# A change to a kernel

A Trainium2 kernel in raw Bass. Each change is traced through the code before it is run; then its result is given, and at the end why.

## The inputs

From the reference program:

~~~python
kernel_name = 'mk_xattn_ffn_d2_seqx_r4_5405a5'
~~~

The reference program's inputs, by name, type and shape:

~~~text
x: float32 [16, 100, 512]
ctx_512: float32 [16, 361, 128]
L0_xattn_Wq: float32 [2048, 512]
L0_xattn_w_kc_q: float32 [16, 128, 384]
L0_xattn_w_kc_kv: float32 [16, 128, 128]
L0_xattn_W_qr: float32 [16, 384, 64]
L0_xattn_W_kr: float32 [16, 128, 64]
L0_xattn_Wo: float32 [512, 2048]
L0_ffn_w_gate_up: float32 [4096, 512]
L0_ffn_w_proj: float32 [512, 2048]
L1_xattn_Wq: float32 [512, 512]
L1_xattn_Wkv_expand: float32 [1024, 128]
L1_xattn_Wout: float32 [512, 512]
L1_ffn_gate_weight: float32 [32, 512]
L1_ffn_gate_up_proj: float32 [32, 384, 512]
L1_ffn_down_proj: float32 [32, 512, 192]
L1_ffn_layer_alpha: float32 []
~~~

## The kernel

This version passes the check below. Parts that the changes do not touch are left out, as marked.

~~~python
from contextlib import ExitStack
import numpy as np
import concourse.bass as bass
from concourse import mybir
ALU = mybir.AluOpType
ACT = mybir.ActivationFunctionType
AX = mybir.AxisListType.X
F32 = mybir.dt.float32
F16 = mybir.dt.float16
BF16 = mybir.dt.bfloat16
P = 128
BATCH, SEQ, DIM = 16, 100, 512
TOK = BATCH * SEQ
KT = DIM // P
CB = 4
CH = CB * SEQ
NCH = BATCH // CB
KEYS, DC = 361, 128
KEYT = [128, 128, KEYS - 256]
HEADS, HK, DCQ, RD = 16, 128, 384, 64
# ... lines 21 to 23 left out
QG = 64
HD = DIM // HEADS
NEXP, INTER, TOPK, TAU = 32, 192, 8, 0.05
PAIRS = NEXP // 2
LN_EPS = 1e-5
RMS_EPS = float(np.finfo(np.float32).eps)
MASKED = -1e30
class Steps:
    def __init__(self, core, name, per=1, depth=0):
        self.sem, self.per, self.depth = core.sem(name), per, depth
    def start(self, engine):
        engine.sem_inc(self.sem, self.per * self.depth)
    def after(self, n, part=None):
        return n * self.per + self.depth * self.per + (self.per if part is None else part)
    def room(self, n):
        return n * self.per + self.per
class Slots:
    def __init__(self, core, name, slots, per, depth=0):
        self.of = [Steps(core, f"{name}{p}", per, depth) for p in range(slots)]
    def start(self, engine):
        for s in self.of:
            s.start(engine)
    def __getitem__(self, p):
        return self.of[p]
class Core:
    def __init__(self, nc, whole):
        self.nc, self.whole = nc, whole
    def sem(self, name):
        return self.whole.enter_context(self.nc.semaphore(name))
    def sb(self, ctx, name, shape, dt):
# ... lines 54 to 99 stand in the diff
        kv = core.sb(ctx, "kv_stage", [P, 2, 3, DC], F32)
# ... lines 101 to 214 stand in the diff
        kckv = core.sb(ctx, "kckv", [P, 2, DC], F32)
# ... lines 216 to 373 stand in the diff
    HP = HEADS // 2
    STEPS = CB * GROUPS
    TURNS = HP + 3 * STEPS + KT
    qr_sum, qr_hi = Steps(core, "qr_sum"), Steps(core, "qr_hi")
    qp_sum, qp_hi, qp_lo = Steps(core, "qp_sum"), Steps(core, "qp_hi"), Steps(core, "qp_lo")
    t_free = Steps(core, "turn_bank_taken", depth=2)
    kv_in = Slots(core, "kv_parts_in", 2, per=16)
    scored = Steps(core, "scored")
    peak = Steps(core, "score_peak")
    powered = Steps(core, "exp_done", per=2, depth=2)
    inverse, weighed = Steps(core, "denominator_inverse"), Steps(core, "probs_normal")
    p_turned, p_hi = Steps(core, "probs_turned", per=3), Steps(core, "probs_hi", per=3)
    pv, ctx_hi, ctx_lo = Steps(core, "pv_sum", depth=2 * GROUPS), Steps(core, "ctx_hi"), Steps(core, "ctx_lo", depth=1)
    o_sum, o_copied, o_turned = Steps(core, "o_sum"), Steps(core, "o_copied", depth=2), Steps(core, "o_turned")
    with ExitStack() as ctx:
# ... lines 389 to 394 left out
        small = core.sb(ctx, "sm0", [SEQ, 3, 3, 4], F32)
# ... lines 396 to 401 left out
        with nc.Block() as block:
            @block.sync
            def _(sp):
                with sp.Fori(0, BATCH // 2) as i:
                    for p in range(2):
# ... lines 407 to 409 left out
                        sp.dma_start(kvp[:, p].rearrange("p q j d -> p (q j d)"), core.kv_parts[b]
                                     ).then_inc(kv_in[p].sem, 16)
            @block.tensor
            def _(pe):
# ... lines 414 to 436 left out
                def scores(c, s, e):
                    bi, g = divmod(s, GROUPS)
                    if e == 0:
                        pe.wait_ge(kv_in[bi % 2].sem, kv_in[bi % 2].after(c * (CB // 2) + bi // 2))
# ... lines 441 to 449 left out
                def turn(c, s, u):
# ... lines 451 to 623 left out
def ternary_weights(core, w_dram):
    nc = core.nc
    D = 3
    w_in = Slots(core, "tern_in", D, per=16)
    rounded, spread = Steps(core, "tern_rounded", per=3, depth=D), Steps(core, "tern_spread")
    scaled, masked, made = Steps(core, "tern_scale"), Steps(core, "tern_mask"), Steps(core, "tern_magnitude", per=2)
    stepped, final = Steps(core, "tern_step"), Steps(core, "tern_final", depth=D)
    with ExitStack() as ctx:
# ... lines 632 to 638 left out
        ps = core.banks(ctx, "tern_ps", D)
        with nc.Block() as block:
            @block.sync
            def _(sp):
                with sp.Fori(0, UNITS // D) as i:
                    for p in range(D):
                        sp.wait_ge(rounded.sem, rounded.room(i * D + p))
                        sp.dma_start(w[:, p, :], w_dram[i * D + p]).then_inc(w_in[p].sem, 16)
# ... lines 647 to 658 left out
            def _(pe):
                with pe.Fori(0, UNITS // D) as i:
                    for p in range(D):
                        n = i * D + p
                        pe.wait_ge(rounded.sem, rounded.after(n, 2))
                        nc.tensor.matmul(ps[p][:, :], core.gsum[:, :], a[:, p, :], start=True, stop=True
                                         ).then_inc(spread.sem, 1)
# ... lines 666 to 719 left out
    made, lo = Steps(core, "hidden_product", depth=2), Steps(core, "hidden_lo", depth=2)
    summed, squared = Steps(core, "square_sum"), Steps(core, "squared", depth=2)
    sq_turned, inv = Steps(core, "square_rows"), Steps(core, "inverse_rms", per=6)
    rooted, sq_free = Steps(core, "rms_rooted"), Steps(core, "squares_free", depth=1)
# ... lines 724 to 733 left out
        g_ps = core.banks(ctx, "gate_ps", 2)
# ... lines 735 to 797 left out
                def high(c, t):
                    act.wait_ge(made.sem, made.after(c * HT + t))
                    nc.scalar.activation(hh[:, 0, t, :], hf[:, t % 2, :], ACT.Copy).then_inc(act_hi.sem, 1)
# ... lines 801 to 844 left out
                def low(c, t):
                    dve.wait_ge(act_hi.sem, act_hi.after(c * HT + t))
                    nc.vector.tensor_tensor(hh[:, 1, t, :], hf[:, t % 2, :], hh[:, 0, t, :], ALU.subtract
                                            ).then_inc(lo.sem, 1)
                def inverse(c):
                    k = [0]
                    def done(ins):
                        k[0] += 1
                        ins.then_inc(inv.sem, 1)
                        dve.wait_ge(inv.sem, inv.after(c, k[0]))
# ... lines 855 to 884 left out
    w_in, w_hi, w_lo = core.sem("w1_in"), core.sem("w1_hi"), core.sem("w1_lo")
# ... lines 886 to 891 left out
    turned, p_hi = Steps(core, "turned1", per=4), Steps(core, "p1_hi", per=4)
# ... lines 893 to 898 left out
        wq = core.sb(ctx, "w1_q", [P, 2, KT, DIM], F16)
        wo = core.sb(ctx, "w1_o", [P, 2, KT, DIM], F16)
        wkv = core.sb(ctx, "w1_kv", [P, 2, 2, DIM], F16)
        lat = core.sb(ctx, "lat", [P, 2, 2, CH], F16)
# ... lines 903 to 1057 left out
            def _(pool):
                with pool.Fori(0, NCH) as c:
                    for bi in range(CB):
                        pool.wait_ge(inverse.sem, inverse.after(c * CB + bi))
                        nc.gpsimd.tensor_tensor(pr[:, bi % 3], pr[:, bi % 3],
                                                sm[:, bi % 3, 2, :].unsqueeze(2).to_broadcast([SEQ, HEADS, SEQ]),
                                                ALU.mult).then_inc(weighed.sem, 1)
# ... lines 1065 to 1123 left out
    top, cut, turned, copied = core.sem("route_top"), core.sem("route_cut"), core.sem("route_turned"), core.sem("route_copied")
# ... lines 1125 to 1133 left out
        mx, den, total, best, empty, pick, first, norm = (per_tok[:, k, :] for k in range(8))
        cT = core.sb(ctx, "combine_T", [NEXP, TOK], F32)
        ps = core.banks(ctx, "logit_ps", 1)[0]
# ... lines 1137 to 1143 left out
            def _(sp):
                sp.dma_start(gf[:, :, :], t["gateT"].rearrange("(k p) e -> p k e", p=P)).then_inc(in_, 16)
                sp.dma_start(alpha[:, :], t["alpha"].to_broadcast([SEQ, 1])).then_inc(in_, 16)
                sp.wait_ge(copied, NCH)
                sp.dma_start(core.combine, cT[:, :]).then_inc(done_dma, 16)
                sp.wait_ge(done_dma, 16)
# ... lines 1150 to 1178 left out
                def done(ins):
                    n[0] += 1
                    ins.then_inc(chain, 1)
                    dve.wait_ge(chain, n[0])
# ... lines 1183 to 1228 left out
def experts(core, t):
    nc = core.nc
    SL, BODY = PAIRS * NCH, 2 * NCH
    w_in, c_in = Steps(core, "expert_in", per=32), Slots(core, "combine_in", 2, per=64)
# ... lines 1233 to 1235 left out
    made, h_hi, h_lo = Steps(core, "h2", depth=2), Steps(core, "h2_hi", depth=2), Steps(core, "h2_lo", depth=2)
    down, added = Steps(core, "down2", per=KT, depth=1), Steps(core, "added2", per=2, depth=1)
    cleared = core.sem("acc_cleared")
    with ExitStack() as ctx:
# ... lines 1240 to 1247 left out
        g_ps = core.banks(ctx, "g2_ps", 2)
# ... lines 1249 to 1262 left out
        with nc.Block() as block:
# ... lines 1264 to 1321 left out
            def _(act):
# ... lines 1323 to 1328 left out
                def high(i, l, u):
                    n, b = slot(i, l) * 3 + u, (l * 3 + u) % 2
                    act.wait_ge(made.sem, made.after(n))
                    nc.scalar.activation(hh[:, l % 2, 0, u, :], hf[:, b, :], ACT.Copy).then_inc(h_hi.sem, 1)
# ... lines 1333 to 1380 left out
            def _(dve):
# ... lines 1382 to 1384 left out
                def split_lo(q, wp, k, n):
                    f = slice(k * P, (k + 1) * P)
                    dve.wait_ge(w_hi.sem, w_hi.after(q, 2 * k + 1))
                    nc.vector.scalar_tensor_tensor(wg[:, wp, 1, k, :], stage_gu[:, k, :], W2, wg[:, wp, 0, k, :],
                                                   ALU.mult, ALU.subtract).then_inc(w_lo.sem, 1)
                    dve.wait_ge(w_hi.sem, w_hi.after(q, 2 * k + 2))
                    nc.vector.scalar_tensor_tensor(wd[:, wp, 1, :, f], stage_d[:, :, f], W2, wd[:, wp, 0, :, f],
                                                   ALU.mult, ALU.subtract).then_inc(w_lo.sem, 1)
                def product(i, l, u):
# ... lines 1394 to 1397 left out
                    nc.vector.scalar_tensor_tensor(hf[:, b, :], sg[:, b, :], 1.0 / W2, u_ps[b][:, 0:CH],
                                                   ALU.mult, ALU.mult).then_inc(made.sem, 1)
                def low(i, l, u):
                    n, b = slot(i, l) * 3 + u, (l * 3 + u) % 2
                    dve.wait_ge(h_hi.sem, h_hi.after(n))
                    nc.vector.tensor_tensor(hh[:, l % 2, 1, u, :], hf[:, b, :], hh[:, l % 2, 0, u, :], ALU.subtract
                                            ).then_inc(h_lo.sem, 1)
                def add(i, l):
                    ch = l % NCH
                    for m in range(0, KT, 2):
                        dve.wait_ge(down.sem, down.after(slot(i, l), m + 2))
                        acc = core.accT[:, m:m + 2, ch * CH:(ch + 1) * CH]
                        nc.vector.tensor_tensor(acc, d_ps[:, m:m + 2, 0:CH], acc, ALU.add).then_inc(added.sem, 1)
# ... lines 1411 to 1431 left out
def finish(core, out):
    nc = core.nc
    copied, turned = Steps(core, "end_copied"), Steps(core, "end_turned", depth=2)
# ... lines 1435 to 1437 left out
    with ExitStack() as ctx:
        cols = core.sb(ctx, "end_cols", [P, 2, KT, SEQ], F32)
        ps = core.banks(ctx, "end_ps", 2)
        with nc.Block() as block:
            @block.scalar
            def _(act):
                with act.Fori(0, BATCH // 2) as i:
                    for p in range(2):
                        b = i * 2 + p
                        act.wait_ge(turned.sem, turned.room(b))
                        nc.scalar.activation(cols[:, p], core.accT[:, :, bass.ds(b * SEQ, SEQ)], ACT.Copy
                                             ).then_inc(copied.sem, 1)
            @block.tensor
            def _(pe):
                turned.start(pe)
                with pe.Fori(0, BATCH // 2) as i:
                    for p in range(2):
# ... lines 1455 to 1460 left out
                        last.then_inc(turned.sem, 1)
            @block.vector
            def _(dve):
                added.start(dve)
                with dve.Fori(0, BATCH // 2) as i:
                    for p in range(2):
                        b = i * 2 + p
                        dve.wait_ge(turned.sem, turned.after(b))
# ... lines 1469 to 1480 left out
def rope_tables():
# ... lines 1482 to 1484 left out
    sin, cos = (np.repeat(fn(f), 2, axis=-1).astype(np.float32) for fn in (np.sin, np.cos))
# ... lines 1486 to 1488 left out
def build(nc, t, out):
    with ExitStack() as whole:
        core = Core(nc, whole)
        core.kv_parts = nc.dram_tensor("kv_parts", [BATCH, P, 4 * 3 * DC], F16, kind="Internal").ap()
        core.lat_parts = nc.dram_tensor("lat_parts", [P, 2, TOK], F16, kind="Internal").ap()
        core.combine = nc.dram_tensor("combine", [NEXP, TOK], F32, kind="Internal").ap()
        core.x_rows = core.sb(whole, "x_rows", [SEQ, BATCH, DIM], F32)
        core.hT_hi = core.sb(whole, "hT_hi", [P, KT, TOK], F16)
        core.hT_lo = core.sb(whole, "hT_lo", [P, KT, TOK], F16)
        core.ident = core.sb(whole, "ident", [P, P], F32)
        core.ident_b = core.sb(whole, "ident_b", [P, P], BF16)
        core.gsum = core.sb(whole, "gsum", [P, P], BF16)
# ... lines 1501 to 1510 stand in the diff
            core.N_hi = core.sb(layer, "N_hi", [P, HEADS, DIM], F16)
# ... lines 1512 to 1518 stand in the diff
            core.wt = core.sb(layer, "wt", [P, UNITS, DIM], BF16)
            ternary_weights(core, t["tern"])
            ffn0(core)
        layer_norm(core, "ln2")
        attention1(core, t)
        layer_norm(core, "ln3")
        core.accT = core.sb(whole, "accT", [P, KT, TOK], F32)
        route(core, t)
        experts(core, t)
        finish(core, out)
def laid_out(i):
    f = {k: np.asarray(v) for k, v in i.items()}
    cos, sin = rope_tables()
# ... lines 1532 to 1561 left out
~~~

## The check

Each version is built for the chip and then run in the instruction-level simulator with its race detector on. The run must end, and the outputs must be finite and agree with the reference within bounds. A version can fail by a data race, a semaphore race, a deadlock, NaN or inf, wrong values, a read of memory that it has not written, or a refusal by the build. The simulator fills memory that was never written with NaN and refuses most reads of bytes that still belong to an earlier tile.

## Change 1, to the kernel above

~~~diff
--- before.py
+++ after.py
@@ -54,46 +54,146 @@
         return ctx.enter_context(self.nc.sbuf_tensor(name, shape, dt))
     def banks(self, ctx, name, n, dt=F32):
         return [ctx.enter_context(self.nc.psum_tensor(f"{name}{i}", [P, 512], dt)) for i in range(n)]
-def constants(core, tabs):
+def constants(core, pool):
+    nc, made = core.nc, core.made
+    n = [0]
+    def alone(ins):
+        n[0] += 1
+        ins.then_inc(made, 1)
+        pool.wait_ge(made, n[0])
+    def identity():
+        alone(nc.gpsimd.memset(core.ident[:, :], 0.0))
+        alone(nc.gpsimd.affine_select(out=core.ident[:, :], in_=core.ident[:, :], compare_op=ALU.not_equal,
+                                      fill=1.0, base=0, pattern=[[-1, P]], channel_multiplier=1))
+        assert n[0] == IDENT_MADE
+    def others():
+        alone(nc.gpsimd.memset(core.unseen[:, :, :], 0.0))
+        alone(nc.gpsimd.memset(core.ones[:, :], 1.0))
+        alone(nc.gpsimd.memset(core.gsum[:, :], 0.0))
+        for e in range(NEXP):
+            alone(nc.gpsimd.memset(core.descend[:, e:e + 1], float(NEXP - e)))
+        alone(nc.gpsimd.affine_select(out=core.unseen[:, :, :], in_=core.unseen[:, :, :], compare_op=ALU.is_ge,
+                                      fill=1.0, base=0, pattern=[[0, 4], [-1, SEQ]], channel_multiplier=1))
+        alone(nc.gpsimd.tensor_scalar(core.causal[:, :, :], core.unseen[:, :, :], MASKED, None, ALU.mult))
+        for g in range(P // QG):
+            alone(nc.gpsimd.memset(core.gsum[g * QG:(g + 1) * QG, g * QG:(g + 1) * QG], 1.0))
+        alone(nc.gpsimd.tensor_copy(core.ident_b[:, :], core.ident[:, :]))
+    return identity, others
+IDENT_MADE = 2
+C_SCALE, KR_SCALE, N_SCALE = 256.0, 16.0, 16.0
+QR_DOWN = 16.0
+QP_DOWN = C_SCALE / QR_DOWN * KR_SCALE
+class LayerNorm:
+    def __init__(self, core, ctx, tag, group, banks=2):
+        self.core, self.group, self.nb = core, group, banks
+        self.stat, self.small = Steps(core, f"{tag}_stats", per=group), Steps(core, f"{tag}_small", per=12)
+        self.rooted, self.normed = Steps(core, f"{tag}_rooted"), Steps(core, f"{tag}_normed")
+        self.turned, self.hi = Steps(core, f"{tag}_turned", depth=2), Steps(core, f"{tag}_hi")
+        self.lo = Steps(core, f"{tag}_lo", depth=banks)
+        self.st = core.sb(ctx, f"{tag}_st", [SEQ, group, 6], F32)
+        self.t = core.sb(ctx, f"{tag}_t", [SEQ, 10, group], F32)
+        self.h = core.sb(ctx, f"{tag}_h", [SEQ, 2, DIM], F32)
+        self.ps = core.banks(ctx, f"{tag}_ps", banks)
+    def cols(self, ap, b):
+        return ap[:, :, bass.ds(b * SEQ, SEQ)]
+    def sums(self, p):
+        return self.ps[p % self.nb][:, 0:KT * SEQ].rearrange("p (k s) -> p k s", k=KT)
+    def statistics(self, dve, g):
+        nc, st = self.core.nc, self.st
+        mean_sum, diff, m2, mean, d2, var, std, r0, q, rstd = (self.t[:, k, :] for k in range(10))
+        steps = [0]
+        def done(ins):
+            steps[0] += 1
+            ins.then_inc(self.small.sem, 1)
+            dve.wait_ge(self.small.sem, self.small.after(g, steps[0]))
+        for j in range(self.group):
+            row = self.core.x_rows[:, bass.ds(g * self.group + j, 1), :].rearrange("p b f -> p (b f)")
+            nc.vector.bn_stats(st[:, j, :], row).then_inc(self.stat.sem, 1)
+        dve.wait_ge(self.stat.sem, self.stat.after(g))
+        done(nc.vector.tensor_tensor(mean_sum, st[:, :, 1], st[:, :, 4], ALU.add))
+        done(nc.vector.tensor_tensor(diff, st[:, :, 1], st[:, :, 4], ALU.subtract))
+        done(nc.vector.tensor_tensor(m2, st[:, :, 2], st[:, :, 5], ALU.add))
+        done(nc.vector.tensor_scalar(mean, mean_sum, 0.5, None, ALU.mult))
+        done(nc.vector.tensor_tensor(d2, diff, diff, ALU.mult))
+        done(nc.vector.scalar_tensor_tensor(var, d2, DIM / 4.0, m2, ALU.mult, ALU.add))
+        done(nc.vector.tensor_scalar(var, var, 1.0 / DIM, LN_EPS, ALU.mult, ALU.add))
+        dve.wait_ge(self.rooted.sem, self.rooted.after(g))
+        done(nc.vector.reciprocal(r0, std))
+        done(nc.vector.tensor_tensor(q, r0, r0, ALU.mult))
+        done(nc.vector.tensor_tensor(q, q, var, ALU.mult))
+        done(nc.vector.tensor_scalar(q, q, -0.5, 1.5, ALU.mult, ALU.add))
+        done(nc.vector.tensor_tensor(rstd, r0, q, ALU.mult))
+    def root(self, act, g):
+        act.wait_ge(self.small.sem, self.small.after(g, 7))
+        self.core.nc.scalar.activation(self.t[:, 6, :], self.t[:, 5, :], ACT.Sqrt).then_inc(self.rooted.sem, 1)
+    def norm(self, dve, b, p, j):
+        dve.wait_ge(self.turned.sem, self.turned.room(b))
+        row = self.core.x_rows[:, bass.ds(b, 1), :].rearrange("p b f -> p (b f)")
+        self.core.nc.vector.tensor_scalar(self.h[:, p, :], row, self.t[:, 3, bass.ds(j, 1)],
+                                          self.t[:, 9, bass.ds(j, 1)], ALU.subtract, ALU.mult
+                                          ).then_inc(self.normed.sem, 1)
+    def turn(self, pe, b, p):
+        pe.wait_ge(self.normed.sem, self.normed.after(b))
+        pe.wait_ge(self.lo.sem, self.lo.room(b))
+        for k in range(KT):
+            last = self.core.nc.tensor.transpose(self.ps[p % self.nb][:, k * SEQ:(k + 1) * SEQ],
+                                                 self.h[:, p, k * P:(k + 1) * P], self.core.ident[0:SEQ, 0:SEQ])
+        last.then_inc(self.turned.sem, 1)
+    def high(self, act, b, p):
+        act.wait_ge(self.turned.sem, self.turned.after(b))
+        self.core.nc.scalar.activation(self.cols(self.core.hT_hi, b), self.sums(p), ACT.Copy).then_inc(self.hi.sem, 1)
+    def low(self, dve, b, p):
+        dve.wait_ge(self.hi.sem, self.hi.after(b))
+        self.core.nc.vector.tensor_tensor(self.cols(self.core.hT_lo, b), self.sums(p), self.cols(self.core.hT_hi, b),
+                                          ALU.subtract).then_inc(self.lo.sem, 1)
+    def start_pe(self, pe):
+        self.turned.start(pe)
+    def start_dve(self, dve):
+        self.lo.start(dve)
+def layer_norm(core, tag):
+    with ExitStack() as ctx:
+        ln = LayerNorm(core, ctx, tag, BATCH)
+        with core.nc.Block() as block:
+            @block.vector
+            def _(dve):
+                ln.start_dve(dve)
+                ln.statistics(dve, 0)
+                ln.norm(dve, 0, 0, 0)
+                with dve.Fori(0, BATCH // 2 - 1) as i:
+                    ln.norm(dve, i * 2 + 1, 1, i * 2 + 1)
+                    ln.low(dve, i * 2, 0)
+                    ln.norm(dve, i * 2 + 2, 0, i * 2 + 2)
+                    ln.low(dve, i * 2 + 1, 1)
+                ln.norm(dve, BATCH - 1, 1, BATCH - 1)
+                ln.low(dve, BATCH - 2, 0)
+                ln.low(dve, BATCH - 1, 1)
+            @block.tensor
+            def _(pe):
+                ln.start_pe(pe)
+                with pe.Fori(0, BATCH // 2) as i:
+                    for p in range(2):
+                        ln.turn(pe, i * 2 + p, p)
+            @block.scalar
+            def _(act):
+                ln.root(act, 0)
+                with act.Fori(0, BATCH // 2) as i:
+                    for p in range(2):
+                        ln.high(act, i * 2 + p, p)
+def prepare(core, w):
     nc = core.nc
-    made, loaded = core.sem("const_made"), core.sem("x_loaded")
-    with nc.Block() as block:
-        @block.sync
-        def _(sp):
-            sp.dma_start(core.x_rows[:, :, :], tabs["x"].rearrange("b s d -> s b d")).then_inc(loaded, 16)
-            sp.wait_ge(loaded, 16)
-        @block.gpsimd
-        def _(pool):
-            n = [0]
-            def alone(ins):
-                n[0] += 1
-                ins.then_inc(made, 1)
-                pool.wait_ge(made, n[0])
-            alone(nc.gpsimd.memset(core.ident[:, :], 0.0))
-            alone(nc.gpsimd.memset(core.unseen[:, :, :], 0.0))
-            alone(nc.gpsimd.memset(core.ones[:, :], 1.0))
-            alone(nc.gpsimd.memset(core.gsum[:, :], 0.0))
-            for e in range(NEXP):
-                alone(nc.gpsimd.memset(core.descend[:, e:e + 1], float(NEXP - e)))
-            alone(nc.gpsimd.affine_select(out=core.ident[:, :], in_=core.ident[:, :], compare_op=ALU.not_equal,
-                                          fill=1.0, base=0, pattern=[[-1, P]], channel_multiplier=1))
-            alone(nc.gpsimd.affine_select(out=core.unseen[:, :, :], in_=core.unseen[:, :, :], compare_op=ALU.is_ge,
-                                          fill=1.0, base=0, pattern=[[0, 4], [-1, SEQ]], channel_multiplier=1))
-            alone(nc.gpsimd.tensor_scalar(core.causal[:, :, :], core.unseen[:, :, :], MASKED, None, ALU.mult))
-            for g in range(P // QG):
-                alone(nc.gpsimd.memset(core.gsum[g * QG:(g + 1) * QG, g * QG:(g + 1) * QG], 1.0))
-            alone(nc.gpsimd.tensor_copy(core.ident_b[:, :], core.ident[:, :]))
-def prepare_context(core, ctx_dram, rope_cos, rope_sin):
-    nc = core.nc
-    tab_in, clear = core.sem("rope_tables_in"), core.sem("kv_pad_clear")
+    assert BATCH == HEADS
+    DQT = DCQ // P
+    x_in, tab_in, clear, kr_in = (core.sem(n) for n in ("x_in", "rope_tables_in", "kv_pad_clear", "kr_in"))
+    kr_hi, kr_lo = core.sem("kr_hi_done"), core.sem("kr_lo_done")
     kv_in = Slots(core, "kv_in", 2, per=32)
-    prod = Steps(core, "rope_products", per=3, depth=2)
-    roped = Steps(core, "kv_roped")
-    lat_turned = Steps(core, "latent_turned", depth=2)
-    turned = Steps(core, "kv_turned", depth=2)
-    hi = Steps(core, "kv_hi", per=3)
-    lo = Steps(core, "kv_lo", per=3, depth=2)
+    prod, roped = Steps(core, "rope_products", per=3, depth=2), Steps(core, "kv_roped")
+    lat_turned, turned = Steps(core, "latent_turned", depth=2), Steps(core, "kv_turned", depth=2)
+    hi, lo = Steps(core, "kv_hi", per=3), Steps(core, "kv_lo", per=3, depth=2)
     saved = Slots(core, "kv_saved", 2, per=32, depth=1)
+    w_in = Slots(core, "head_weights_in", 2, per=80)
+    g_sum, g_copied = Steps(core, "g_sum"), Steps(core, "g_copied")
+    n_sum, c_sum = Steps(core, "n_sum", depth=2), Steps(core, "c_sum", depth=2)
+    f_hi, f_lo = Steps(core, "fuse_hi", per=2), Steps(core, "fuse_lo", per=2, depth=2)
     with ExitStack() as ctx:
         cos = core.sb(ctx, "rope_cos", [P, 3, DC], F32)
         sin = core.sb(ctx, "rope_sin", [P, 3, DC], F32)
@@ -101,114 +201,8 @@
         a = core.sb(ctx, "rope_a", [P, 2, 3, DC], F32)
         s = core.sb(ctx, "rope_s", [P, 2, 3, DC], F32)
         r = core.sb(ctx, "kv_rope", [P, 2, 3, DC], F32)
-        cols = core.banks(ctx, "kv_cols_ps", 2)
-        lat = core.banks(ctx, "lat_ps", 2)
         parts = core.sb(ctx, "kv_parts_sb", [P, 2, 4, 3, DC], F16)
         lat_parts = core.sb(ctx, "lat_parts_sb", [P, 2, 2, SEQ], F16)
-        def sums(p):
-            return cols[p][:, 0:3 * P].rearrange("p (j d) -> p j d", j=3)
-        with nc.Block() as block:
-            @block.sync
-            def _(sp):
-                saved.start(sp)
-                sp.dma_start(cos[:, :, :], rope_cos.rearrange("(j p) d -> p j d", p=P)).then_inc(tab_in, 16)
-                sp.dma_start(sin[:, :, :], rope_sin.rearrange("(j p) d -> p j d", p=P)).then_inc(tab_in, 16)
-                sp.wait_ge(clear, 1)
-                def load(b, p):
-                    sp.wait_ge(lat_turned.sem, lat_turned.room(b))
-                    sp.wait_ge(prod.sem, prod.room(b))
-                    sp.dma_start(kv[:, p, 0:2, :], ctx_dram[b, 0:2 * P, :].rearrange("(j p) d -> p j d", p=P)
-                                 ).then_inc(kv_in[p].sem, 16)
-                    sp.dma_start(kv[0:KEYT[2], p, 2, :], ctx_dram[b, 2 * P:KEYS, :]).then_inc(kv_in[p].sem, 16)
-                def save(b, p):
-                    sp.wait_ge(lo.sem, lo.after(b))
-                    sp.dma_start(core.kv_parts[b], parts[:, p].rearrange("p q j d -> p (q j d)")
-                                 ).then_inc(saved[p].sem, 16)
-                    sp.dma_start(core.lat_parts[:, :, bass.ds(b * SEQ, SEQ)], lat_parts[:, p]).then_inc(saved[p].sem, 16)
-                load(0, 0)
-                load(1, 1)
-                with sp.Fori(0, BATCH // 2 - 1) as i:
-                    for p in range(2):
-                        save(i * 2 + p, p)
-                        load(i * 2 + p + 2, p)
-                save(BATCH - 2, 0)
-                save(BATCH - 1, 1)
-                for p in range(2):
-                    sp.wait_ge(saved[p].sem, saved[p].after(BATCH // 2 - 1))
-            @block.gpsimd
-            def _(pool):
-                nc.gpsimd.memset(kv[:, :, 2, :], 0.0).then_inc(clear, 1)
-                prod.start(pool)
-                pool.wait_ge(tab_in, 32)
-                h = DC // 2
-                with pool.Fori(0, BATCH // 2) as i:
-                    for p in range(2):
-                        b = i * 2 + p
-                        pool.wait_ge(kv_in[p].sem, kv_in[p].after(i))
-                        nc.gpsimd.tensor_tensor(a[:, p], kv[:, p], cos[:, :, :], ALU.mult).then_inc(prod.sem, 1)
-                        nc.gpsimd.tensor_tensor(s[:, p, :, 0:h], kv[:, p, :, h:DC], sin[:, :, 0:h],
-                                                ALU.mult).then_inc(prod.sem, 1)
-                        nc.gpsimd.tensor_tensor(s[:, p, :, h:DC], kv[:, p, :, 0:h], sin[:, :, h:DC],
-                                                ALU.mult).then_inc(prod.sem, 1)
-                        pool.wait_ge(prod.sem, prod.after(b))
-                        pool.wait_ge(turned.sem, turned.room(b))
-                        pool.wait_ge(lo.sem, lo.room(b))
-                        nc.gpsimd.tensor_tensor(r[:, p], a[:, p], s[:, p], ALU.add).then_inc(roped.sem, 1)
-                        pool.wait_ge(roped.sem, roped.after(b))
-            @block.tensor
-            def _(pe):
-                lat_turned.start(pe)
-                turned.start(pe)
-                with pe.Fori(0, BATCH // 2) as i:
-                    for p in range(2):
-                        b = i * 2 + p
-                        pe.wait_ge(kv_in[p].sem, kv_in[p].after(i))
-                        pe.wait_ge(lo.sem, lo.room(b))
-                        nc.tensor.transpose(lat[p][:, 0:SEQ], kv[0:SEQ, p, 0, :], core.ident[0:SEQ, 0:SEQ]
-                                            ).then_inc(lat_turned.sem, 1)
-                        pe.wait_ge(roped.sem, roped.after(b))
-                        for j in range(3):
-                            last = nc.tensor.transpose(cols[p][:, j * P:(j + 1) * P], r[:, p, j, :], core.ident[:, :])
-                        last.then_inc(turned.sem, 1)
-            @block.scalar
-            def _(act):
-                with act.Fori(0, BATCH // 2) as i:
-                    for p in range(2):
-                        b = i * 2 + p
-                        act.wait_ge(lat_turned.sem, lat_turned.after(b))
-                        act.wait_ge(saved[p].sem, saved[p].room(i))
-                        nc.scalar.activation(lat_parts[:, p, 0, :], lat[p][:, 0:SEQ], ACT.Copy).then_inc(hi.sem, 1)
-                        act.wait_ge(roped.sem, roped.after(b))
-                        nc.scalar.activation(parts[:, p, 0], r[:, p], ACT.Copy).then_inc(hi.sem, 1)
-                        act.wait_ge(turned.sem, turned.after(b))
-                        nc.scalar.activation(parts[:, p, 2], sums(p), ACT.Copy).then_inc(hi.sem, 1)
-            @block.vector
-            def _(dve):
-                lo.start(dve)
-                with dve.Fori(0, BATCH // 2) as i:
-                    for p in range(2):
-                        b = i * 2 + p
-                        dve.wait_ge(hi.sem, hi.after(b, 1))
-                        nc.vector.tensor_tensor(lat_parts[:, p, 1, :], lat[p][:, 0:SEQ], lat_parts[:, p, 0, :],
-                                                ALU.subtract).then_inc(lo.sem, 1)
-                        dve.wait_ge(hi.sem, hi.after(b, 2))
-                        nc.vector.tensor_tensor(parts[:, p, 1], r[:, p], parts[:, p, 0], ALU.subtract
-                                                ).then_inc(lo.sem, 1)
-                        dve.wait_ge(hi.sem, hi.after(b, 3))
-                        nc.vector.tensor_tensor(parts[:, p, 3], sums(p), parts[:, p, 2], ALU.subtract
-                                                ).then_inc(lo.sem, 1)
-C_SCALE, KR_SCALE, N_SCALE = 256.0, 16.0, 16.0
-QR_DOWN = 16.0
-QP_DOWN = C_SCALE / QR_DOWN * KR_SCALE
-def fuse_weights(core, w):
-    nc = core.nc
-    w_in, kr_in = Slots(core, "head_weights_in", 2, per=80), core.sem("kr_in")
-    g_sum, g_copied = Steps(core, "g_sum"), Steps(core, "g_copied")
-    n_sum, c_sum = Steps(core, "n_sum", depth=2), Steps(core, "c_sum", depth=2)
-    hi, lo = Steps(core, "fuse_hi", per=2), Steps(core, "fuse_lo", per=2, depth=2)
-    kr_hi, kr_lo = core.sem("kr_hi_done"), core.sem("kr_lo_done")
-    DQT = DCQ // P
-    with ExitStack() as ctx:
         kcq = core.sb(ctx, "kcq", [P, 2, DQT, HK], F32)
         wqr = core.sb(ctx, "wqr", [P, 2, DQT, RD], F32)
         wq = core.sb(ctx, "wq", [P, 2, DIM], F32)
@@ -216,158 +210,191 @@
         wo = core.sb(ctx, "wo", [P, 2, DIM], F32)
         g = core.sb(ctx, "g", [P, 2, RD], F32)
         kr = core.sb(ctx, "kr", [P, HEADS // 2, DC], F32)
-        g_ps = core.banks(ctx, "g_ps", 2)
-        c_ps = core.banks(ctx, "c_ps", 2)
+        ln = LayerNorm(core, ctx, "ln0", BATCH)
+        kv_ps = core.banks(ctx, "kv_cols_ps", 2)
+        gc_ps = core.banks(ctx, "gc_ps", 2)
         n_ps = core.banks(ctx, "n_ps", 2)
+        def key_cols(p):
+            return kv_ps[p][:, 0:3 * P].rearrange("p (j d) -> p j d", j=3)
+        def lat_cols(p):
+            return kv_ps[p][:, 3 * P:3 * P + SEQ]
         def c_sums(p):
-            return c_ps[p][:, 0:KT * RD].rearrange("p (t r) -> p t r", t=KT)
+            return gc_ps[p][:, 0:KT * RD].rearrange("p (t r) -> p t r", t=KT)
+        def g_sums(p):
+            return gc_ps[p][:, KT * RD:KT * RD + RD]
         with nc.Block() as block:
             @block.sync
             def _(sp):
+                def load_context(b, p):
+                    sp.wait_ge(lat_turned.sem, lat_turned.room(b))
+                    sp.wait_ge(prod.sem, prod.room(b))
+                    sp.dma_start(kv[:, p, 0:2, :], w["ctx"][b, 0:2 * P, :].rearrange("(j p) d -> p j d", p=P)
+                                 ).then_inc(kv_in[p].sem, 16)
+                    sp.dma_start(kv[0:KEYT[2], p, 2, :], w["ctx"][b, 2 * P:KEYS, :]).then_inc(kv_in[p].sem, 16)
+                def save_context(b, p):
+                    sp.wait_ge(lo.sem, lo.after(b))
+                    sp.dma_start(core.kv_parts[b], parts[:, p].rearrange("p q j d -> p (q j d)")
+                                 ).then_inc(saved[p].sem, 16)
+                    sp.dma_start(core.lat_parts[:, :, bass.ds(b * SEQ, SEQ)], lat_parts[:, p]).then_inc(saved[p].sem, 16)
+                def load_head(h, p):
+                    sp.wait_ge(n_sum.sem, n_sum.room(h))
+                    sp.wait_ge(c_sum.sem, c_sum.room(h))
+                    sp.dma_start(kcq[:, p], w["kcqT"][h].rearrange("(j p) k -> p j k", p=P)).then_inc(w_in[p].sem, 16)
+                    sp.dma_start(wqr[:, p], w["W_qr"][h].rearrange("(j p) r -> p j r", p=P)).then_inc(w_in[p].sem, 16)
+                    sp.dma_start(wq[:, p], w["Wq"][h]).then_inc(w_in[p].sem, 16)
+                    sp.dma_start(kckv[:, p], w["kckv"][h]).then_inc(w_in[p].sem, 16)
+                    sp.dma_start(wo[:, p], w["WoT"][h]).then_inc(w_in[p].sem, 16)
+                saved.start(sp)
+                sp.wait_ge(clear, 1)
+                load_context(0, 0)
+                sp.dma_start(cos[:, :, :], w["cos"].rearrange("(j p) d -> p j d", p=P)).then_inc(tab_in, 16)
+                sp.dma_start(sin[:, :, :], w["sin"].rearrange("(j p) d -> p j d", p=P)).then_inc(tab_in, 16)
+                load_head(0, 0)
+                sp.dma_start(core.x_rows[:, :, :], w["x"].rearrange("b s d -> s b d")).then_inc(x_in, 16)
+                load_context(1, 1)
+                load_head(1, 1)
                 sp.dma_start(kr[:, :, :], w["krT"]).then_inc(kr_in, 16)
-                with sp.Fori(0, HEADS // 2) as i:
+                with sp.Fori(0, BATCH // 2 - 1) as i:
                     for p in range(2):
-                        h = i * 2 + p
-                        sp.wait_ge(n_sum.sem, n_sum.room(h))
-                        sp.wait_ge(c_sum.sem, c_sum.room(h))
-                        sp.dma_start(kcq[:, p], w["kcqT"][h].rearrange("(j p) k -> p j k", p=P)).then_inc(w_in[p].sem, 16)
-                        sp.dma_start(wqr[:, p], w["W_qr"][h].rearrange("(j p) r -> p j r", p=P)).then_inc(w_in[p].sem, 16)
-                        sp.dma_start(wq[:, p], w["Wq"][h]).then_inc(w_in[p].sem, 16)
-                        sp.dma_start(kckv[:, p], w["kckv"][h]).then_inc(w_in[p].sem, 16)
-                        sp.dma_start(wo[:, p], w["WoT"][h]).then_inc(w_in[p].sem, 16)
+                        b = i * 2 + p
+                        save_context(b, p)
+                        load_context(b + 2, p)
+                        load_head(b + 2, p)
+                save_context(BATCH - 2, 0)
+                save_context(BATCH - 1, 1)
+                for p in range(2):
+                    sp.wait_ge(saved[p].sem, saved[p].after(BATCH // 2 - 1))
+            @block.gpsimd
+            def _(pool):
+                identity, others = constants(core, pool)
+                nc.gpsimd.memset(kv[:, :, 2, :], 0.0).then_inc(clear, 1)
+                pool.wait_ge(clear, 1)
+                identity()
+                prod.start(pool)
+                pool.wait_ge(tab_in, 32)
+                half = DC // 2
+                with pool.Fori(0, BATCH // 2) as i:
+                    for p in range(2):
+                        b = i * 2 + p
+                        pool.wait_ge(kv_in[p].sem, kv_in[p].after(i))
+                        nc.gpsimd.tensor_tensor(a[:, p], kv[:, p], cos[:, :, :], ALU.mult).then_inc(prod.sem, 1)
+                        nc.gpsimd.tensor_tensor(s[:, p, :, 0:half], kv[:, p, :, half:DC], sin[:, :, 0:half],
+                                                ALU.mult).then_inc(prod.sem, 1)
+                        nc.gpsimd.tensor_tensor(s[:, p, :, half:DC], kv[:, p, :, 0:half], sin[:, :, half:DC],
+                                                ALU.mult).then_inc(prod.sem, 1)
+                        pool.wait_ge(prod.sem, prod.after(b))
+                        pool.wait_ge(turned.sem, turned.room(b))
+                        pool.wait_ge(lo.sem, lo.room(b))
+                        nc.gpsimd.tensor_tensor(r[:, p], a[:, p], s[:, p], ALU.add).then_inc(roped.sem, 1)
+                        pool.wait_ge(roped.sem, roped.after(b))
+                others()
             @block.tensor
             def _(pe):
-                n_sum.start(pe)
-                c_sum.start(pe)
-                with pe.Fori(0, HEADS // 2) as i:
+                def turn_latent(i, b, p):
+                    pe.wait_ge(kv_in[p].sem, kv_in[p].after(i))
+                    pe.wait_ge(lo.sem, lo.room(b))
+                    nc.tensor.transpose(lat_cols(p), kv[0:SEQ, p, 0, :], core.ident[0:SEQ, 0:SEQ]
+                                        ).then_inc(lat_turned.sem, 1)
+                def turn_keys(b, p):
+                    pe.wait_ge(roped.sem, roped.after(b))
+                    for j in range(3):
+                        last = nc.tensor.transpose(kv_ps[p][:, j * P:(j + 1) * P], r[:, p, j, :], core.ident[:, :])
+                    last.then_inc(turned.sem, 1)
+                def inner(i, h, p):
+                    pe.wait_ge(w_in[p].sem, w_in[p].after(i))
+                    pe.wait_ge(f_lo.sem, f_lo.room(h))
+                    for j in range(DQT):
+                        last = nc.tensor.matmul(g_sums(p), kcq[:, p, j, :], wqr[:, p, j, :],
+                                                start=(j == 0), stop=(j == DQT - 1))
+                    last.then_inc(g_sum.sem, 1)
+                    nc.tensor.matmul(n_ps[p][:, :], kckv[:, p, :], wo[:, p, :], start=True, stop=True
+                                     ).then_inc(n_sum.sem, 1)
+                def outer(h, p):
+                    pe.wait_ge(g_copied.sem, g_copied.after(h))
+                    for t in range(KT):
+                        last = nc.tensor.matmul(gc_ps[p][:, t * RD:(t + 1) * RD], wq[:, p, t * P:(t + 1) * P],
+                                                g[:, p, :], start=True, stop=True)
+                    last.then_inc(c_sum.sem, 1)
+                for ring in (lat_turned, turned, n_sum, c_sum):
+                    ring.start(pe)
+                ln.start_pe(pe)
+                pe.wait_ge(core.made, IDENT_MADE)
+                with pe.Fori(0, BATCH // 2) as i:
                     for p in range(2):
-                        h = i * 2 + p
-                        pe.wait_ge(w_in[p].sem, w_in[p].after(i))
-                        pe.wait_ge(lo.sem, lo.room(h))
-                        for j in range(DQT):
-                            last = nc.tensor.matmul(g_ps[p][:, 0:RD], kcq[:, p, j, :], wqr[:, p, j, :],
-                                                    start=(j == 0), stop=(j == DQT - 1))
-                        last.then_inc(g_sum.sem, 1)
-                        nc.tensor.matmul(n_ps[p][:, :], kckv[:, p, :], wo[:, p, :], start=True, stop=True
-                                         ).then_inc(n_sum.sem, 1)
-                        pe.wait_ge(g_copied.sem, g_copied.after(h))
-                        for t in range(KT):
-                            last = nc.tensor.matmul(c_ps[p][:, t * RD:(t + 1) * RD], wq[:, p, t * P:(t + 1) * P],
-                                                    g[:, p, :], start=True, stop=True)
-                        last.then_inc(c_sum.sem, 1)
+                        n = i * 2 + p
+                        turn_latent(i, n, p)
+                        turn_keys(n, p)
+                        inner(i, n, p)
+                        ln.turn(pe, n, p)
+                        outer(n, p)
             @block.scalar
             def _(act):
+                def context_hi(i, b, p):
+                    act.wait_ge(lat_turned.sem, lat_turned.after(b))
+                    act.wait_ge(saved[p].sem, saved[p].room(i))
+                    nc.scalar.activation(lat_parts[:, p, 0, :], lat_cols(p), ACT.Copy).then_inc(hi.sem, 1)
+                    act.wait_ge(roped.sem, roped.after(b))
+                    nc.scalar.activation(parts[:, p, 0], r[:, p], ACT.Copy).then_inc(hi.sem, 1)
+                    act.wait_ge(turned.sem, turned.after(b))
+                    nc.scalar.activation(parts[:, p, 2], key_cols(p), ACT.Copy).then_inc(hi.sem, 1)
+                def inner_hi(h, p):
+                    act.wait_ge(g_sum.sem, g_sum.after(h))
+                    act.wait_ge(c_sum.sem, c_sum.room(h))
+                    nc.scalar.activation(g[:, p, :], g_sums(p), ACT.Copy).then_inc(g_copied.sem, 1)
+                    act.wait_ge(n_sum.sem, n_sum.after(h))
+                    nc.scalar.activation(core.N_hi[:, h, :], n_ps[p][:, :], ACT.Copy, scale=N_SCALE
+                                         ).then_inc(f_hi.sem, 1)
+                def outer_hi(h, p):
+                    act.wait_ge(c_sum.sem, c_sum.after(h))
+                    nc.scalar.activation(core.C_hi[:, :, bass.ds(h * RD, RD)], c_sums(p), ACT.Copy, scale=C_SCALE
+                                         ).then_inc(f_hi.sem, 1)
+                ln.root(act, 0)
                 act.wait_ge(kr_in, 16)
                 nc.scalar.activation(core.kr_hi[:, :, :], kr[:, :, :], ACT.Copy, scale=KR_SCALE).then_inc(kr_hi, 1)
-                with act.Fori(0, HEADS // 2) as i:
+                with act.Fori(0, BATCH // 2) as i:
                     for p in range(2):
-                        h = i * 2 + p
-                        act.wait_ge(g_sum.sem, g_sum.after(h))
-                        act.wait_ge(c_sum.sem, c_sum.room(h))
-                        nc.scalar.activation(g[:, p, :], g_ps[p][:, 0:RD], ACT.Copy).then_inc(g_copied.sem, 1)
-                        act.wait_ge(n_sum.sem, n_sum.after(h))
-                        nc.scalar.activation(core.N_hi[:, h, :], n_ps[p][:, :], ACT.Copy, scale=N_SCALE
-                                             ).then_inc(hi.sem, 1)
-                        act.wait_ge(c_sum.sem, c_sum.after(h))
-                        nc.scalar.activation(core.C_hi[:, :, bass.ds(h * RD, RD)], c_sums(p), ACT.Copy, scale=C_SCALE
-                                             ).then_inc(hi.sem, 1)
+                        n = i * 2 + p
+                        context_hi(i, n, p)
+                        inner_hi(n, p)
+                        ln.high(act, n, p)
+                        outer_hi(n, p)
             @block.vector
             def _(dve):
+                def context_lo(b, p):
+                    dve.wait_ge(hi.sem, hi.after(b, 1))
+                    nc.vector.tensor_tensor(lat_parts[:, p, 1, :], lat_cols(p), lat_parts[:, p, 0, :],
+                                            ALU.subtract).then_inc(lo.sem, 1)
+                    dve.wait_ge(hi.sem, hi.after(b, 2))
+                    nc.vector.tensor_tensor(parts[:, p, 1], r[:, p], parts[:, p, 0], ALU.subtract
+                                            ).then_inc(lo.sem, 1)
+                    dve.wait_ge(hi.sem, hi.after(b, 3))
+                    nc.vector.tensor_tensor(parts[:, p, 3], key_cols(p), parts[:, p, 2], ALU.subtract
+                                            ).then_inc(lo.sem, 1)
+                def inner_lo(h, p):
+                    dve.wait_ge(f_hi.sem, f_hi.after(h, 1))
+                    nc.vector.scalar_tensor_tensor(core.N_lo[:, h, :], n_ps[p][:, :], N_SCALE, core.N_hi[:, h, :],
+                                                   ALU.mult, ALU.subtract).then_inc(f_lo.sem, 1)
+                def outer_lo(h, p):
+                    dve.wait_ge(f_hi.sem, f_hi.after(h, 2))
+                    nc.vector.scalar_tensor_tensor(core.C_lo[:, :, bass.ds(h * RD, RD)], c_sums(p), C_SCALE,
+                                                   core.C_hi[:, :, bass.ds(h * RD, RD)], ALU.mult, ALU.subtract
+                                                   ).then_inc(f_lo.sem, 1)
                 lo.start(dve)
+                f_lo.start(dve)
+                ln.start_dve(dve)
+                dve.wait_ge(x_in, 16)
+                ln.statistics(dve, 0)
                 dve.wait_ge(kr_hi, 1)
                 nc.vector.scalar_tensor_tensor(core.kr_lo[:, :, :], kr[:, :, :], KR_SCALE, core.kr_hi[:, :, :],
                                                ALU.mult, ALU.subtract).then_inc(kr_lo, 1)
-                with dve.Fori(0, HEADS // 2) as i:
+                with dve.Fori(0, BATCH // 2) as i:
                     for p in range(2):
-                        h = i * 2 + p
-                        dve.wait_ge(hi.sem, hi.after(h, 1))
-                        nc.vector.scalar_tensor_tensor(core.N_lo[:, h, :], n_ps[p][:, :], N_SCALE, core.N_hi[:, h, :],
-                                                       ALU.mult, ALU.subtract).then_inc(lo.sem, 1)
-                        dve.wait_ge(hi.sem, hi.after(h, 2))
-                        nc.vector.scalar_tensor_tensor(core.C_lo[:, :, bass.ds(h * RD, RD)], c_sums(p), C_SCALE,
-                                                       core.C_hi[:, :, bass.ds(h * RD, RD)], ALU.mult, ALU.subtract
-                                                       ).then_inc(lo.sem, 1)
-def layer_norm(core, tag):
-    nc = core.nc
-    stat, small, rooted = core.sem(f"{tag}_stats"), core.sem(f"{tag}_small"), core.sem(f"{tag}_rooted")
-    normed = Steps(core, f"{tag}_normed")
-    turned = Steps(core, f"{tag}_turned", depth=2)
-    hi = Steps(core, f"{tag}_hi")
-    lo = Steps(core, f"{tag}_lo", depth=2)
-    x = core.x_rows
-    with ExitStack() as ctx:
-        st = core.sb(ctx, f"{tag}_st", [SEQ, BATCH, 6], F32)
-        t = core.sb(ctx, f"{tag}_t", [SEQ, 10, BATCH], F32)
-        h = core.sb(ctx, f"{tag}_h", [SEQ, 2, DIM], F32)
-        ps = core.banks(ctx, f"{tag}_ps", 2)
-        mean_sum, diff, m2, mean, d2, var, std, r0, q, rstd = (t[:, k, :] for k in range(10))
-        def cols(ap, b):
-            return ap[:, :, bass.ds(b * SEQ, SEQ)]
-        def sums(p):
-            return ps[p][:, 0:KT * SEQ].rearrange("p (k s) -> p k s", k=KT)
-        with nc.Block() as block:
-            @block.vector
-            def _(dve):
-                steps = [0]
-                def done(ins):
-                    steps[0] += 1
-                    ins.then_inc(small, 1)
-                    dve.wait_ge(small, steps[0])
-                lo.start(dve)
-                with dve.Fori(0, BATCH) as b:
-                    nc.vector.bn_stats(st[:, b, :], x[:, b, :]).then_inc(stat, 1)
-                dve.wait_ge(stat, BATCH)
-                done(nc.vector.tensor_tensor(mean_sum, st[:, :, 1], st[:, :, 4], ALU.add))
-                done(nc.vector.tensor_tensor(diff, st[:, :, 1], st[:, :, 4], ALU.subtract))
-                done(nc.vector.tensor_tensor(m2, st[:, :, 2], st[:, :, 5], ALU.add))
-                done(nc.vector.tensor_scalar(mean, mean_sum, 0.5, None, ALU.mult))
-                done(nc.vector.tensor_tensor(d2, diff, diff, ALU.mult))
-                done(nc.vector.scalar_tensor_tensor(var, d2, DIM / 4.0, m2, ALU.mult, ALU.add))
-                done(nc.vector.tensor_scalar(var, var, 1.0 / DIM, LN_EPS, ALU.mult, ALU.add))
-                dve.wait_ge(rooted, 1)
-                done(nc.vector.reciprocal(r0, std))
-                done(nc.vector.tensor_tensor(q, r0, r0, ALU.mult))
-                done(nc.vector.tensor_tensor(q, q, var, ALU.mult))
-                done(nc.vector.tensor_scalar(q, q, -0.5, 1.5, ALU.mult, ALU.add))
-                done(nc.vector.tensor_tensor(rstd, r0, q, ALU.mult))
-                def norm(b, p):
-                    dve.wait_ge(turned.sem, turned.room(b))
-                    nc.vector.tensor_scalar(h[:, p, :], x[:, b, :], t[:, 3, bass.ds(b, 1)], t[:, 9, bass.ds(b, 1)],
-                                            ALU.subtract, ALU.mult).then_inc(normed.sem, 1)
-                def low(b, p):
-                    dve.wait_ge(hi.sem, hi.after(b))
-                    nc.vector.tensor_tensor(cols(core.hT_lo, b), sums(p), cols(core.hT_hi, b), ALU.subtract
-                                            ).then_inc(lo.sem, 1)
-                norm(0, 0)
-                with dve.Fori(0, BATCH // 2 - 1) as i:
-                    norm(i * 2 + 1, 1)
-                    low(i * 2, 0)
-                    norm(i * 2 + 2, 0)
-                    low(i * 2 + 1, 1)
-                norm(BATCH - 1, 1)
-                low(BATCH - 2, 0)
-                low(BATCH - 1, 1)
-            @block.tensor
-            def _(pe):
-                turned.start(pe)
-                with pe.Fori(0, BATCH // 2) as i:
-                    for p in range(2):
-                        b = i * 2 + p
-                        pe.wait_ge(normed.sem, normed.after(b))
-                        pe.wait_ge(lo.sem, lo.room(b))
-                        for k in range(KT):
-                            last = nc.tensor.transpose(ps[p][:, k * SEQ:(k + 1) * SEQ], h[:, p, k * P:(k + 1) * P],
-                                                       core.ident[0:SEQ, 0:SEQ])
-                        last.then_inc(turned.sem, 1)
-            @block.scalar
-            def _(act):
-                act.wait_ge(small, 7)
-                nc.scalar.activation(std, var, ACT.Sqrt).then_inc(rooted, 1)
-                with act.Fori(0, BATCH // 2) as i:
-                    for p in range(2):
-                        b = i * 2 + p
-                        act.wait_ge(turned.sem, turned.after(b))
-                        nc.scalar.activation(cols(core.hT_hi, b), sums(p), ACT.Copy).then_inc(hi.sem, 1)
+                        n = i * 2 + p
+                        ln.norm(dve, n, p, n)
+                        context_lo(n, p)
+                        inner_lo(n, p)
+                        ln.low(dve, n, p)
+                        outer_lo(n, p)
 def attention0(core):
     nc = core.nc
     x, hT_hi, hT_lo = core.x_rows, core.hT_hi, core.hT_lo
@@ -1501,10 +1528,8 @@
         core.unseen = core.sb(whole, "unseen", [SEQ, 4, SEQ], BF16)
         core.causal = core.sb(whole, "causal", [SEQ, 4, SEQ], BF16)
         core.ones = core.sb(whole, "ones", [P, 1], F32)
+        core.made = core.sem("const_made")
         core.descend = core.sb(whole, "descend", [SEQ, NEXP], F32)
-        constants(core, t)
-        prepare_context(core, t["ctx"], t["cos"], t["sin"])
-        layer_norm(core, "ln0")
         with ExitStack() as layer:
             core.C_hi = core.sb(layer, "C_hi", [P, KT, HEADS * RD], F16)
             core.C_lo = core.sb(layer, "C_lo", [P, KT, HEADS * RD], F16)
@@ -1512,7 +1537,7 @@
             core.N_lo = core.sb(layer, "N_lo", [P, HEADS, DIM], F16)
             core.kr_hi = core.sb(layer, "kr_hi", [P, HEADS // 2, DC], F16)
             core.kr_lo = core.sb(layer, "kr_lo", [P, HEADS // 2, DC], F16)
-            fuse_weights(core, t)
+            prepare(core, t)
             attention0(core)
         layer_norm(core, "ln1")
         with ExitStack() as layer:
~~~

### Trace

1. The hunks in order.
- `constants` becomes a builder of two closures, `identity` and `others`, counting on `core.made`; `IDENT_MADE = 2`.
- `LayerNorm` takes over the body of `layer_norm`: tiles `st`, `t`, `h`, two banks, and semaphores stats/small/rooted/normed/turned/hi/lo. `layer_norm` calls it for the later norms.
- `prepare` merges the x load, `constants`, `prepare_context`, ln0 and `fuse_weights` into one block. The fuse `hi`/`lo` become `f_hi`/`f_lo`.
- PSUM: `cols`+`lat` (4 banks) become `kv_ps` (2), `g_ps`+`c_ps` (4) become `gc_ps` (2), with `n_ps` (2) and ln0 (2).
- The five engine programs are interleaved per index n.
- `build` creates `core.made` and calls `prepare` inside `layer`.

2. Space. PSUM: ln 2 + kv 2 + gc 2 + n 2 = 8 banks of 512 fp32, exactly the 8 that exist. Columns: keys 0:384, latent 384:484, within 512; c 0:256, g 256:320, within 512. SBUF: `prepare` holds roughly 45 KiB, the layer tiles 52 KiB, and x_rows with hT about 58 KiB, well below the 208 KiB usable.

3. Does anything read the constants before they are written? PE does `pe.wait_ge(core.made, IDENT_MADE)` before its first transpose. `identity()` makes exactly two `alone` calls, memset then affine_select, each waited on by pool, so made = 2 means that ident is final. Pool is the only incrementer. The other constants are made by `others()` at the end of pool's program, and nothing printed inside `prepare` reads them. `ident_b` copies ident after its wait. The order is sound.

4. Do the first loads start? `load_context(0, 0)` waits lat_turned.room(0) = 1 and prod.room(0) = 3; the starts give 2 and 6. `load_context(1, 1)` needs 2 and 6, also met. `load_head(1, 1)` needs n_sum and c_sum at 2, which the starts supply. `clear` comes from pool's first memset, before anything that waits on a DMA. x and kr are then issued without further waits.

5. Is there a cycle? For n = 0, DVE waits x_in, runs seven small steps, ACT waits small.after(0, 7) = 7 and roots, and DVE finishes 12 steps. ACT then waits kr_in and signals kr_hi, and DVE goes on to norm(0). PE runs turn_latent, turn_keys (roped from pool), inner, ln.turn (normed from DVE before context_lo), outer (g_copied from ACT's inner_hi). ACT and DVE follow the same order: context, inner, ln, outer. SP at b = 0 saves after lo.after(0) = 9 (6 from start plus 3), then loads 2 when n_sum.room(2) = 3 and c_sum reaches 3, i.e. outer(0) done. At n = 2, ACT waits saved[0].room(1) = 64: 32 from start plus the save of 0, already issued. The last trip, n = 14, needs loads made at b = 12, and the final saves need lo.after(14) and lo.after(15). Every wait points to earlier work, so nothing circles.

6. Semaphore counts across DMAs. Two loads share `kv_in[p]`, yet the next is issued only after lat_turned for that slot, which PE reaches after kv_in was full. `w_in[p]` is likewise guarded by n_sum and c_sum. `saved[p]` for b + 2 follows lo(b + 2), hence hi(b + 2), hence ACT's saved room wait. No increment overtakes a wait.

7. gc_ps sharing: can PE write c while ACT reads g in the same bank? `outer` waits `g_copied.after(h)`, incremented by ACT's g read itself. `inner` for h waits f_lo.room(h) = 2h + 2; with 4 from start, both lows of h - 2 are done, and these follow the ACT reads. The `start=True` matmuls clear bits of the whole bank, but each c block is a single matmul and the g group is finished by then. This sharing holds.

8. kv_ps sharing: can PE write keys while the latent columns of the same bank are read? For b = 0, p = 0:
- PE: `nc.tensor.transpose(lat_cols(p), ...)` increments lat_turned, then `pe.wait_ge(roped.sem, roped.after(b))`, then three transposes into `kv_ps[p][:, j * P:(j + 1) * P]`.
- ACT: after lat_turned.after(0) = 3 and the saved room, `activation(lat_parts[:, p, 0, :], lat_cols(p), ACT.Copy)`.
- DVE: after hi.after(0, 1) = 1, it reads `lat_cols(p)`.

What would order PE's keys after those reads? Only roped. Pool's roped(b) waits kv_in, prod.after(b), turned.room(b) and lo.room(b). lo.room(0) = 3 is met by the start value 6; at b = 2 lo.room(2) = 9 means that lo(0) is finished. Both concern b - 2, never hi or lo of b itself. So PE's write to bank kv_ps[0] at partitions 0-127 is unordered with ACT's and DVE's latent reads there.

9. Does disjointness of columns save it? The Trainium skill's PSUM page says that two engines on one bank and quadrant collide even at disjoint columns, and that guards must go by bank and quadrant. The latent and key transposes both write all 128 partitions. Before the change, `lat` and `cols` were separate banks, so the same waits were enough; `lo.room(b)` before the latent transpose still guards only reuse.

10. A second pair in the same bank: ACT's read of `key_cols(p)` waits roped and turned, but not DVE's first lo. DVE may still be reading `lat_cols(p)`; hi.after(b, 1) permits it at any time after. That is another unordered pair on one bank.

11. Remaining places. r[p] is rewritten only after turned(b - 2) and all lo(b - 2). ln banks: `turn` waits lo.room(b), `high` waits turned, `low` waits hi. n_ps: PE waits f_lo.room, ACT reads after n_sum, DVE after f_hi. These close by their printed waits. The later norms with group BATCH use the same 12 steps, small.after(0, k) = k.

12. Weighing: no deadlock, no wrong count, no unwritten read found. The outstanding fault is the merged kv_ps bank, present in each of the 16 trips. On the first trip ACT is late because it waits for x and kr, so actual overlap in time varies, but nothing orders the accesses. The forecast is a PSUM bank conflict between PE's key transposes and the ACT or DVE latent reads.

Verdict before the run: it fails with a data race (chance of passing: 17 in 100).

### Result

The version failed with a data race.

~~~text
PsumBankConflict: PSUM bank conflict (core 0): Activation READ(kv_cols_ps0) and the earlier PE WRITE(kv_cols_ps0) both use PSUM bank 2, partitions 0-31, and nothing orders them: the earlier instruction is PE instruction #4 and engine Activation is only synchronized with PE instructions through #1.
Prior Instruction I-386 :  PE Matmult out=[dt.float32@kv_cols_ps0_set+256:[[512, 128], [1, 128]]] in=[dt.float32@ident_set:[[128, 128], [1, 128]], dt.float32@kv_rope_set+256:[[768, 128], [1, 128]]] start_tensor_calc=True stop_tensor_calc=True is_transpose=True tile_size=(128, 128) tile_position=(0, 0)  update:S[kv_turned]++1
Current Instruction I-469 : ACT Activation wait:S[kv_saved0]>=R[Activation_tmp_466] out=[dt.float16@lat_parts_sb_set:[[400, 128], [1, 100]]] in=[dt.float32@kv_cols_ps0_set+384:[[512, 128], [1, 100]], 0, 1, 0] func=ActivationFunctionType.Copy  update:S[kv_hi]++1
~~~

## Trying a fix

Step 8 found it: PE #4, I-386, writes keys at `+256`; Activation I-469 reads the latent at `+384`, ordered only through PE #1. `turn_keys` must wait for DVE's first `lo` of `b`, which follows ACT's read and covers both pairs.

~~~diff
--- before.py
+++ after.py
@@ -298,4 +298,5 @@
                 def turn_keys(b, p):
                     pe.wait_ge(roped.sem, roped.after(b))
+                    pe.wait_ge(lo.sem, lo.after(b, 1))
                     for j in range(3):
                         last = nc.tensor.transpose(kv_ps[p][:, j * P:(j + 1) * P], r[:, p, j, :], core.ident[:, :])
~~~

`lo.after(b, 1)` is 3b + 7, first reached by DVE's latent subtraction, itself after ACT's latent copy. Keys then follow both reads, and `turned` carries that order to ACT's key read. The new risk is a cycle: DVE needs `ln.norm` of `b`, whose `turned.room` needs only turn b - 2, and ACT needs no key before the latent copy. Only DVE increments `lo`. A second hidden fault is the remaining risk. Chance of passing: 90 in 100.

The patched version passed the check.

The pass bears out that the wait in `turn_keys` is enough; the patched version was not run on a chip. The patch cures the fault: the keys now follow both latent reads through the wait on `lo`. It gives up their overlap with those reads, and holds back PE's later work too. By the code, the same wait before Pool's `r` add would also serve, since `roped` passes the order on; no run tested that.

## Why change 1 failed

The Trainium skill's PSUM page gives the deciding rule: two engines may not access one bank and quadrant at once, even in disjoint columns. Before the change `lat` and `cols` were separate banks, so the same waits sufficed.

A chip is exposed too: the page measured an error status and wrong data when such accesses overlap. Whether these accesses overlap in time on a chip was not tested.

The trace in hindsight. Step 8 decided it by asking what orders PE's key writes after the latent reads, and step 9 supplied the bank and quadrant rule. Step 12's "16 trips" miscounts: `Fori(0, BATCH // 2)` makes 8 trips of two indices each, 16 indices in all.

The result settles the pair of ACT's latent read and PE's key write. The DVE latent read against PE's key writes, and step 10's ACT key read against the DVE latent read, were not reported. By the code both are real in the failing version. The patched version orders both: the keys wait for DVE's latent subtraction, and ACT's key read waits for `turned`. The verdict rests on printed lines.

To carry over. When a change packs two results into one PSUM bank, check that any two accesses to that bank by different engines, reads against reads included, are ordered wherever they share a quadrant, since disjoint columns do not separate them.
